# A change to a kernel

A Trainium2 kernel in raw Bass. Each change is traced through the code before it is run; then its result is given, and at the end why.

## The inputs

From the reference program:

~~~python
kernel_name = 'mk_sandwich_d1_jaxref_r8_4e29d8'
~~~

The reference program's inputs, by name, type and shape:

~~~text
L0_attn_x: float32 [16, 512, 128]
L0_attn_ln_w: float32 [4, 128]
L0_attn_ln_b: float32 [4, 128]
L0_attn_log_dt: float32 [4, 128]
L0_attn_A_re_log: float32 [4, 128, 32]
L0_attn_A_im: float32 [4, 128, 32]
L0_attn_C_re: float32 [4, 128, 32]
L0_attn_C_im: float32 [4, 128, 32]
L0_attn_D_skip: float32 [4, 128]
L0_attn_W_out: float32 [4, 256, 128]
L0_attn_b_out: float32 [4, 256]
L0_ffn_w1: float32 [8, 512, 128]
L0_ffn_w2: float32 [8, 128, 256]
L0_ffn_router_w: float32 [8, 128]
~~~

## The kernel

This version passes the check below. Parts that the changes do not touch are left out, as marked.

~~~python
import concourse.bass as bass
from concourse import mybir
from contextlib import ExitStack
P = 128
NL, H, N = 4, 128, 32
B, L = 16, 512
J = L // P
TILES = J * B
CHUNK = 16
CHUNKS = TILES // CHUNK
PART = 8
NORMS = TILES // PART
QUADS = TILES // 4
DVE_TILES = 1
FIRST_DVE_TILES = 2
NORMS_BEFORE = QUADS * (4 - FIRST_DVE_TILES) + (NL - 1) * QUADS * (4 - DVE_TILES)
# ... lines 17 to 29 stand in the diff
XTS = [(2 * P * tiles + E * (XP - 1)) // XP for _, tiles in SEGMENTS]
FIRSTS = [sum(XTS[:g]) for g in range(SEGS)]
EXPERT_TILES = sum(XTS)
MOST_X = max(XTS)
UNROLL = 4
# ... lines 35 to 40 stand in the diff
SLOTS = 12
# ... lines 42 to 49 stand in the diff
KPAD = 128
KROW = KPAD + L
EPS = 1e-5
F32 = mybir.dt.float32
F16 = mybir.dt.float16
# ... lines 55 to 63 left out
Z_SCALE = 1024.0
K_SCALE = 8192.0
W_SCALE = 256.0
I_SCALE = 16.0
# ... lines 68 to 72 left out
class Steps:
    def __init__(self, eng, sem, base=0):
        self.eng, self.sem, self.base, self.n = eng, sem, base, 0
    def done(self, ins):
        ins.then_inc(self.sem, 1)
# ... lines 78 to 125 stand in the diff
    y_sorted = [nc.dram_tensor(f"y_sorted{g}", [XTS[g] * XP, H], F32) for g in range(SEGS)]
    ctx = ExitStack()
    with ctx:
        def sb(name, shape):
            return ctx.enter_context(nc.sbuf_tensor(name, shape, F32))
        def sem(name):
            return ctx.enter_context(nc.semaphore(name))
        psum = ctx.enter_context(nc.psum_tensor("bank", [P, 8, 512], F32))
        bank = [psum[:, i, :] for i in range(8)]
# ... lines 135 to 158 left out
        ident = sb("ident", [P, P])
# ... lines 160 to 179 left out
        def var_part(p):
            return var[:, p % 2 * PART:(p % 2 + 1) * PART]
        def gate_of(q):
            return psum[:, q % 2 * 2:q % 2 * 2 + 2, :].rearrange("p b (t n) -> p (b t) n", t=2)[:, :, H:2 * H]
# ... lines 184 to 190 stand in the diff
            return buf[:, :, :].rearrange("p c t -> p (c t)")[:, quads[0] * 4:(quads[-1] + 1) * 4]
        par = ln_tmp[:, 4:12, :]
        sm = sb("sm", [P, 16, H])
        d_row = glu_work[:].rearrange("p a b n -> p (a b n)").rearrange("p (h b) -> p h b", h=H)
# ... lines 195 to 223 left out
        at = [0]
        def part(n, *dims):
            piece = toep_flat[:, at[0]:at[0] + n]
            at[0] += n
# ... lines 228 to 235 stand in the diff
        w1_row = toep_flat[:, 0:E * WE].bitcast(F16).rearrange("p (k m) -> p k m", k=2)
        w2_row = toep_flat[:, E * WE:E * WE + E * 2 * H].bitcast(F16)
        equal, left = (part(MOST_CHOICE * E).rearrange("p (t e) -> p t e", e=E) for _ in range(2))
        found = part(MOST_CHOICE).rearrange("p (t o) -> p t o", o=1)
        logits = part(TILES * E).rearrange("p (t e) -> p t e", e=E)
# ... lines 241 to 249 stand in the diff
        slot = part(2 * TILES).bitcast(U32).rearrange("p (k t) -> p k t", k=2)
        eps_of = part(TILES)
        slot_f = part(2 * MOST).rearrange("p (k t) -> p k t", k=2)
        hot_of = part(2 * MOST_CHOICE * E).rearrange("p (k t e) -> p k t e", k=2, e=E)
        place = part(MOST * E).rearrange("p (t e) -> p t e", e=E)
        n_tiles, ends, base = (part(E) for _ in range(3))
        past = part(MOST_X * E).rearrange("p (i e) -> p i e", e=E)
        owner_f = part(MOST_X)
        at[0] = -(-at[0] // 4) * 4
        owner_of = part(EXPERT_TILES).bitcast(I32)
        mask = part(MOST_CHOICE * E // 2).bitcast(BF16).rearrange("p (t e) -> p t e", e=E)
        below = part(P // 2).bitcast(BF16)
        all_ones = part(P // 2).bitcast(BF16)
        xT_dense = part(DENSE_PAIRS * XP).bitcast(F16).rearrange("p (s n) -> p s n", s=DENSE_PAIRS)
        dense_sum = part(4 * len(DENSE) * H).rearrange("p (t h) -> p t h", h=H)
        dense_lead, dense_gate = (part(4 * len(DENSE) * E).rearrange("p (t e) -> p t e", e=E) for _ in range(2))
        tile_no = part(MOST_X)
# ... lines 267 to 272 stand in the diff
                return dense_sum[:, at_d:at_d + n, :]
            c, at_c = divmod(t, CHUNK)
            buf, at_t = (z_tok, ybuf)[c // 2], c % 2 * 2 * CHUNK + k * CHUNK + at_c
            return buf[:, at_t:at_t + n, :]
# ... lines 277 to 305 left out
        s_x2, s_z2, s_z2T, s_z2sb = sem("x_reloaded"), sem("z2_ready"), sem("z2T_psum"), sem("z2T_ready")
# ... lines 307 to 309 left out
        s_logits, s_lread, s_mask = sem("logits"), sem("logits_read"), sem("mask_ready")
        s_prefix, s_slots, s_mc = sem("prefix_psum"), sem("slots_ready"), sem("moe_const")
        s_fill = sem("sorted_zeroed")
        s_ew = [sem(f"expert_weights{i}") for i in range(3)]
        s_scat = [sem(f"scattered{g}") for g in range(SEGS)]
        s_gath = [sem(f"gathered{i}") for i in range(len(PIECES))]
        s_xt = [sem(f"x_tile_loaded{k}") for k in range(RING)]
        s_whi, s_wlo = sem("weights_high"), sem("weights_low")
        s_yt = [sem(f"expert_y_stored{k}") for k in range(RING)]
        s_xT, s_xThi, s_xTsb, s_hid, s_silu, s_inner = (sem("xT_psum"), sem("xT_high"), sem("xT_ready"),
                                                        sem("hidden_psum"), sem("silu_done"), sem("inner_ready"))
        s_ihi, s_ilo, s_yps, s_yout = (sem("inner_high"), sem("inner_low"), sem("expert_y_psum"), sem("expert_y_ready"))
        s_dhi, s_dlow, s_dlead, s_dexp, s_acc = (sem("dense_high"), sem("dense_low"), sem("dense_logits_less_top"),
                                                 sem("dense_exp"), sem("dense_sums"))
# ... lines 324 to 334 left out
        def _(sp):
# ... lines 336 to 406 left out
            sp.wait_ge(s_wlo, 1)
            sp.dma_start(stage[2], w2.rearrange("p e c n -> p e (c n)")).then_inc(s_ew[2], 16)
            def rows(buf, n):
                return buf[n * XP:(n + 1) * XP, :].rearrange("(p t) h -> p (t h)", t=2)
            def load(n):
                g = [n >= first for first in FIRSTS].count(True) - 1
                if n == FIRSTS[g]:
                    sp.wait_ge(s_scat[g], 16 * 2 * SEGMENTS[g][1])
                if n >= RING:
                    sp.wait_ge(s_xT, n - RING + 1)
                sp.dma_start(x_tile[:, n % RING].rearrange("p t h -> p (t h)"),
# ... lines 418 to 431 stand in the diff
                sp.dma_start(out[:, tiles, :], hres[:, tiles, :]).then_inc(s_out, 16)
            sp.wait_ge(s_out, 16 * len(PIECES))
        @block.gpsimd
        def _(pool):
            nc.gpsimd.memset(ln_tmp[:, 0:4, :], 0.0).then_inc(s_const, 1)
            nc.gpsimd.iota(iota[:, 0:NB], pattern=[[1, NB]], base=0, channel_multiplier=0,
                           allow_small_or_imprecise_dtypes=True).then_inc(s_iota, 1)
            nc.gpsimd.memset(ident[:, :], 0.0).then_inc(s_sel, 1)
# ... lines 440 to 450 left out
            nc.gpsimd.affine_select(out=ident[:, :], in_=ident[:, :], compare_op=ALU.not_equal, fill=1.0,
                                    base=0, pattern=[[-1, P]], channel_multiplier=1).then_inc(s_sel, 1)
            nc.gpsimd.affine_select(out=d_sel[:, :, 0:1], in_=d_sel[:, :, 0:1], compare_op=ALU.not_equal, fill=1.0,
                                    base=0, pattern=[[-N, NL], [0, 1]], channel_multiplier=1).then_inc(s_sel, 1)
# ... lines 455 to 461 left out
            def moments_of(steps, quads, stats, sums, diff, m2, s_in):
                n = len(quads) * 4
                first = quads[0] % 4 * 4
# ... lines 465 to 502 left out
            nc.gpsimd.affine_select(out=below, in_=all_ones, compare_op=ALU.is_gt, fill=0.0,
                                    base=0, pattern=[[1, P]], channel_multiplier=-1).then_inc(s_mc, 1)
            last_layer = Steps(pool, s_moment, (NL - 1) * MOMENT_STEPS)
            def h_moments(u):
                pool.wait_ge(s_bn, (NL - 1) * TILES + (PAIRS[u][-1] + 1) * 4)
                moments_of(last_layer, PAIRS[u], stats, sums, diff, m2, s_norm_in)
# ... lines 509 to 531 stand in the diff
                if g == 0 and from_dma == 0:
# ... lines 533 to 539 stand in the diff
            def gather(i):
                first, n = PIECES[i]
                g = [first >= start for start, _ in SEGMENTS].count(True) - 1
# ... lines 543 to 552 stand in the diff
            h_moments(0)
            h_moments(1)
            for u in range(2, 6):
                h_moments(u)
                z2_moments(u - 2)
            h_moments(6)
            scatter(0, 0, 4)
            h_moments(7)
# ... lines 561 to 567 stand in the diff
                gather(i)
        @block.scalar
        def _(act):
# ... lines 571 to 575 left out
            A(sm[:, 3, :], sm[:, 1, :], ACT.Tanh, scale=0.5).then_inc(s_exp1, 1)
            for a in range(NA):
                A(p_mag[:, :, a], sm[:, 1, :], ACT.Exp, scale=float(NB * a)).then_inc(s_pmag_done, 1)
            for b in range(NB):
                A(q_mag[:, :, b], sm[:, 1, :], ACT.Exp, scale=float(b)).then_inc(s_qmag_done, 1)
# ... lines 581 to 583 left out
            A(sm[:, 6, :], sm[:, 4, :], ACT.Sin, scale=0.5).then_inc(s_e2, 1)
            A(sm[:, 7, :], sm[:, 4, :], ACT.Abs).then_inc(s_act, 1)
            act.wait_ge(s_pcyc, 2)
            A(p_sin, p_ang, ACT.Sin, scale=-TURN).then_inc(s_ptrig, 1)
            act.wait_ge(s_act, 1)
            A(sm[:, 8, :], sm[:, 7, :], ACT.Sin, bias=half_pi[:, 0:1], scale=-1.0).then_inc(s_e2, 1)
# ... lines 590 to 592 left out
            A(p_cnt, p_ang, ACT.Sin, bias=half_pi[:, 0:1], scale=-TURN).then_inc(s_ptrig, 1)
            act.wait_ge(s_qcyc, 1)
            A(q_im, q_ang, ACT.Sin, scale=TURN).then_inc(s_qtrig, 1)
# ... lines 596 to 598 left out
            A(q_re, q_ang, ACT.Sin, bias=half_pi[:, 0:1], scale=-TURN).then_inc(s_qtrig, 1)
            def block(g):
                act.wait_ge(s_kps, g + 1)
                for layer in range(NL):
                    rows = slice(layer * N, (layer + 1) * N)
                    for k, src in ((0, cp_re), (1, cp_im)):
                        A(cp_blk[rows, g % 2, k, :, layer, :], src[rows, g * 16:(g + 1) * 16, :],
                          ACT.Copy).then_inc(s_blk, 1)
# ... lines 607 to 697 left out
            def high_weights(i):
# ... lines 699 to 701 left out
                A(pair_of[i][:, 0], stage[i], ACT.Copy, scale=W_SCALE).then_inc(s_whi, 1)
            def normalize_h(q):
                act.wait_ge(s_norm_in, CHUNKS + (NL - 1) * len(UNITS) + q // 2 + 1)
# ... lines 705 to 707 left out
                for k in range(4):
                    A(unit_bufs[q % len(unit_bufs)][:, k, :], hres[:, q * 4 + k, :], ACT.Identity,
                      scale=rstd_q[:, k:k + 1], bias=shift_q[:, k:k + 1]).then_inc(s_norm, 1)
            def normalize_z2(q):
# ... lines 712 to 716 left out
                for k in range(4):
                    A(ybuf[:, q * 4 + k, :], hres[:, q * 4 + k, :], ACT.Identity,
                      scale=rstd_q[:, k:k + 1], bias=shift_q[:, k:k + 1]).then_inc(s_z2, 1)
            def z2T_copy(q):
                act.wait_ge(s_z2T, q + 1)
                if q in DENSE:
                    pairs = slice(2 * DENSE.index(q), 2 * DENSE.index(q) + 2)
                    A(xT_dense[:, pairs, 0:XP], bank[4].rearrange("p (s n) -> p s n", s=2), ACT.Copy, scale=2.0 * Z_SCALE).then_inc(s_dhi, 1)
                if q - 2 in DENSE:
                    act.wait_ge(s_dlow, DENSE.index(q - 2) + 1)
                A(z2T[:, q % 2, :], bank[4], ACT.Copy).then_inc(s_z2sb, 1)
            for q in range(QUADS + 10):
# ... lines 729 to 732 left out
                if q in WEIGHT_STEPS:
                    high_weights(WEIGHT_STEPS.index(q))
                if q >= 10:
                    z2T_copy(q - 10)
                if 4 <= q < QUADS + 4:
                    normalize_h(q - 4)
                if 9 <= q < QUADS + 9:
# ... lines 740 to 777 stand in the diff
                act.wait_ge(s_last_in, i + 1)
                for t in range(first, first + n):
                    y1 = y_of(0, t)[:, 0, :]
                    A(y1, y1, ACT.Identity, scale=all_tiles(rstd_of)[:, t:t + 1],
                      bias=all_tiles(shift_of)[:, t:t + 1]).then_inc(s_last, 1)
        @block.tensor
        def _(pe):
            MM = nc.tensor.matmul
            pe.wait_ge(s_same, NL)
            pe.wait_ge(s_bound_in, 1)
            MM(bank[2][:, 0:H], same_layer, sm[:, 0, :], start=True, stop=True).then_inc(s_bound, 1)
            pe.wait_ge(s_pw, 1)
            pe.wait_ge(s_sel, 5)
            nc.tensor.transpose(bank[3][:, 0:P], sm[:, 0, :], ident[:, :]).then_inc(s_pwT, 1)
            pe.sem_inc(s_kps, 2)
            pe.wait_ge(s_dpad, 1)
            pe.wait_ge(s_qready, 2)
            with pe.Fori(0, 4) as g2:
                for s in range(2):
# ... lines 797 to 800 left out
                    for c in range(16):
                        for k, q in ((0, q_re), (1, q_im)):
                            last = MM(bank[s][0:NL * NA, c * NB:(c + 1) * NB],
# ... lines 804 to 806 left out
                    last.then_inc(s_kps, 1)
            pe.wait_ge(s_ones, 1)
            pe.sem_inc(s_conv, GROUPS)
            pe.wait_ge(s_wts, 16 * 2)
            def convolve(layer):
                pe.wait_ge(s_z, (layer + 1) * QUADS)
                for g in range(GROUPS):
# ... lines 814 to 823 left out
                    last.then_inc(s_conv, 1)
# ... lines 825 to 862 left out
            def z2_transpose(q):
# ... lines 864 to 866 left out
                for t in range(4):
                    last = nc.tensor.transpose(bank[4][:, t * P:(t + 1) * P], ybuf[:, q * 4 + t, :], ident[:, :])
                last.then_inc(s_z2T, 1)
            def route(q):
                c = CHOICE_OF[q]
                pe.wait_ge(s_z2sb, q + 1)
                if q * 4 == CHOICES[c][0] and c > 0:
                    pe.wait_ge(s_lread, c)
                for t in range(4):
                    at_t = (q * 4 + t - CHOICES[c][0]) * E
                    last = MM(bank[5][:, at_t:at_t + E], z2T[:, q % 2, t * P:(t + 1) * P], router_sb[:, :],
                              start=True, stop=True)
                if q in LAST_QUADS:
                    last.then_inc(s_logits, 1)
            def count(c):
                pe.wait_ge(s_mc, 6)
                pe.wait_ge(s_mask, c + 1)
                if c > 0:
                    pe.wait_ge(s_slots, c)
                n = SEGMENTS[c][1]
                skip = SEGMENTS[c][0] - CHOICES[c][0]
                ranks = counts_bank(c)[:, 0:n * E]
                MM(ranks, below, mask[:, skip:skip + n].rearrange("p t e -> p (t e)"), start=True, stop=False)
                for t in range(n - 1):
                    MM(ranks[:, (t + 1) * E:].rearrange("p (t e) -> p t e", e=E), all_ones,
                       mask[:, skip + t:skip + t + 1, :].to_broadcast([P, n - 1 - t, E]), start=False, stop=(t == n - 2))
                for t in range(n):
                    last = MM(counts_bank(c)[:, n * E:n * E + E], all_ones, mask[:, skip + t, :],
                              start=(t == 0), stop=(t == n - 1))
                last.then_inc(s_prefix, 1)
            forward(0)
            for q in range(QUADS + 10):
                if q + 1 < QUADS:
                    forward(q + 1)
                if q >= 10:
                    z2_transpose(q - 10)
                if q < QUADS:
# ... lines 904 to 982 stand in the diff
            TT, STT, TS = V.tensor_tensor, V.scalar_tensor_tensor, V.tensor_scalar
            dve.sem_inc(s_ksb, 2)
            dve.sem_inc(s_glu, 2)
            st = Steps(dve, s_dve)
            def turn_off(out, ang, cnt):
                st.done(TS(cnt, ang, 1.0 / TWO_PI, ROUND, ALU.mult, ALU.add))
                st.after()
                st.done(TS(cnt, cnt, ROUND, None, ALU.subtract))
                st.after()
                st.done(STT(out, cnt, -TWO_PI_HI, ang, ALU.mult, ALU.add))
# ... lines 993 to 1019 left out
            def first_moments(i):
# ... lines 1021 to 1023 left out
                moments(st, lambda k: hres[:, c * CHUNK + k, :], mean_of[:, c], i if i > 0 else None,
                        scale=Z_SCALE if which == "h" else 1.0)
            def first_shift(c):
                dve.wait_ge(s_rstd, c + 1)
                STT(shift_of[:, c], mean_of[:, c], -1.0, rstd_of[:, c], ALU.mult, ALU.mult).then_inc(s_h_in, 1)
# ... lines 1029 to 1333 left out
            def choose(c):
                first, n = CHOICES[c]
                tiles = slice(first, first + n)
                def wide(v):
                    return v.to_broadcast([P, n, E])
                if c == 0:
                    dve.wait_ge(s_mc, 6)
                dve.wait_ge(s_logits, c + 1)
                V.tensor_copy(logits[:, tiles, :], bank[5][:, 0:n * E].rearrange("p (t e) -> p t e", e=E)).then_inc(s_lread, 1)
                dve.wait_ge(s_lread, c + 1)
                values = logits[:, tiles, :]
                if c > 0:
                    dve.wait_ge(s_prefix, c)
                equal_c, found_c = equal[:, 0:n], found[:, 0:n]
                for k in range(2):
                    best, hot = top[:, k, tiles].unsqueeze(2), hot_of[:, k, 0:n]
                    st.done(V.tensor_reduce(best, values, AX.X, ALU.max))
                    st.after()
                    st.done(TT(equal_c, values, wide(best), ALU.is_equal))
                    st.after()
                    st.done(TT(equal_c, equal_c, rank.unsqueeze(1).to_broadcast([P, n, E]), ALU.mult))
                    st.after()
                    st.done(V.tensor_reduce(found_c, equal_c, AX.X, ALU.max))
                    st.after()
                    st.done(TT(hot, equal_c, wide(found_c), ALU.is_equal))
                    st.after()
                    if k == 0:
                        st.done(STT(left[:, 0:n], hot, -1e30, values, ALU.mult, ALU.add))
                        st.after()
                        values = left[:, 0:n]
                TT(mask[:, 0:n], hot_of[:, 0, 0:n], hot_of[:, 1, 0:n], ALU.add).then_inc(s_mask, 1)
                for d, q in enumerate(DENSE):
                    if DENSE_CHOICES[d] == c:
                        quad, quad_d = slice(4 * q, 4 * q + 4), slice(4 * d, 4 * d + 4)
                        TT(dense_lead[:, quad_d], logits[:, quad, :],
                           top[:, 0, quad].unsqueeze(2).to_broadcast([P, 4, E]), ALU.subtract).then_inc(s_dlead, 1)
                        dve.wait_ge(s_mask, c + 1)
                        st.done(V.tensor_copy(dense_gate[:, quad_d], mask[:, 4 * q - first:4 * q - first + 4]))
# ... lines 1372 to 1380 left out
            def leads():
                TT(logits, logits, top[:, 0, :].unsqueeze(2).to_broadcast([P, TILES, E]), ALU.subtract).then_inc(s_lead, 1)
                TT(top[:, 1, :], top[:, 1, :], top[:, 0, :], ALU.subtract).then_inc(s_lead, 1)
# ... lines 1384 to 1388 left out
            def places(g):
                (first, tiles), xt = SEGMENTS[g], XTS[g]
                skip = first - CHOICES[g][0]
                hot_g = hot_of[:, :, skip:skip + tiles]
                dve.wait_ge(s_prefix, g + 1)
                count = counts_bank(g)[:, tiles * E:tiles * E + E]
                st.done(TS(n_tiles, count, 1.0 / XP, (XP - 1.0) / XP - 0.5 + 0.5 / XP, ALU.mult, ALU.add))
                st.after()
                st.done(TS(n_tiles, n_tiles, ROUND, None, ALU.add))
                st.after()
                st.done(TS(n_tiles, n_tiles, ROUND, None, ALU.subtract))
                st.after()
                st.done(V.tensor_tensor_scan(ends, ones8, n_tiles, 0.0, ALU.mult, ALU.add))
                st.after()
                st.done(TT(base, ends, n_tiles, ALU.subtract))
                st.done(TT(past[0:1, 0:xt], tile_no[0:1, 0:xt].unsqueeze(2).to_broadcast([1, xt, E]),
                           ends[0:1].unsqueeze(1).to_broadcast([1, xt, E]), ALU.is_ge))
                st.after()
                st.done(TS(base, base, float(XP), None, ALU.mult))
                st.done(V.tensor_reduce(owner_f[0:1, 0:xt].unsqueeze(2), past[0:1, 0:xt], AX.X, ALU.add))
                st.after()
                st.done(TS(owner_of[0:1, FIRSTS[g]:FIRSTS[g] + xt], owner_f[0:1, 0:xt], E - 1.0, float(WE), ALU.min, ALU.mult))
                ranks = counts_bank(g)[:, 0:tiles * E].rearrange("p (t e) -> p t e", e=E)
                st.done(TT(place[:, 0:tiles], ranks, base.unsqueeze(1).to_broadcast([P, tiles, E]), ALU.add))
                st.after()
                for k in range(2):
                    st.done(TT(hot_g[:, k], hot_g[:, k], place[:, 0:tiles], ALU.mult))
                st.after()
                for k in range(2):
                    st.done(V.tensor_reduce(slot_f[:, k, 0:tiles].unsqueeze(2), hot_g[:, k], AX.X, ALU.add))
                st.after()
                V.tensor_copy(slot[:, :, first:first + tiles], slot_f[:, :, 0:tiles]).then_inc(s_slots, 1)
            for q in range(QUADS + 13):
                if 1 <= q <= QUADS:
                    glu(q - 1)
                    residual(q - 1)
                if q - 1 in WEIGHT_STEPS:
                    low_weights(WEIGHT_STEPS.index(q - 1))
                if 5 <= q < QUADS + 5:
# ... lines 1428 to 1478 stand in the diff
                for k in range(n):
                    st.done(V.bn_stats(stats[:, k, :], y_of(0, first + k)[:, 0, :]))
                if i == 0:
                    token_sums()
                st.after()
                st.done(TT(mean_i, stats[:, 0:n, 1], stats[:, 0:n, 4], ALU.add))
                st.done(TT(diff[:, 0:n], stats[:, 0:n, 1], stats[:, 0:n, 4], ALU.subtract))
# ... lines 1486 to 1494 left out
            def last_shift(i):
                first, n = PIECES[i]
# ... lines 1497 to 1500 left out
                STT(shift_i, mean_i, -1.0, rstd_i, ALU.mult, ALU.mult).then_inc(s_last_in, 1)
            def result(i):
                first, n = PIECES[i]
                tiles = slice(first, first + n)
                dve.wait_ge(s_last, sum(count for _, count in PIECES[:i + 1]))
                TT(hres[:, tiles, :], y_of(0, first, n), hres[:, tiles, :], ALU.add).then_inc(s_res, 1)
# ... lines 1507 to 1514 left out
def kernel(**inputs):
# ... lines 1516 to 1528 left out
    for name, a in zip(_NAMES, laid):
        a = np.ascontiguousarray(a)
        arrays[f"in_{name}"] = a
        args.append(nc.dram_tensor(f"in_{name}", a.shape, mybir.dt.from_np(a.dtype), kind="ExternalInput").ap())
    args.append(nc.dram_tensor("out_0", (P, TILES, H), F32, kind="ExternalOutput").ap())
# ... lines 1534 to 1537 left out
~~~

## The check

Each version is built for the chip and then run in the instruction-level simulator with its race detector on. The run must end, and the outputs must be finite and agree with the reference within bounds. A version can fail by a data race, a semaphore race, a deadlock, NaN or inf, wrong values, a read of memory that it has not written, or a refusal by the build. The simulator fills memory that was never written with NaN and refuses most reads of bytes that still belong to an earlier tile.

## Change 1, to the kernel above

~~~diff
--- before.py
+++ after.py
@@ -17,13 +17,13 @@
 PAIRS = [range(q, q + 2) for q in range(0, QUADS, 2)]
 UNITS = [range(q, q + 2) for q in range(0, QUADS - 2, 2)] + [range(QUADS - 2, QUADS - 1), range(QUADS - 1, QUADS)]
 E, I = 8, 256
-CHOICES = ((0, 12), (12, 20), (32, 16), (48, 16))
+CHOICES = ((0, 12), (12, 24), (36, 20), (56, 8))
 LAST_QUADS = [(first + n) // 4 - 1 for first, n in CHOICES]
 CHOICE_OF = [c for c, (_, n) in enumerate(CHOICES) for _ in range(n // 4)]
 MOST_CHOICE = max(n for _, n in CHOICES)
-DENSE = (3,)
+DENSE = (3, 14, 15)
 DENSE_CHOICES = [CHOICE_OF[q] for q in DENSE]
-SEGMENTS = ((0, 12), (16, 16), (32, 16), (48, 16))
+SEGMENTS = ((0, 12), (16, 20), (36, 20))
 SEGS = len(SEGMENTS)
 MOST = max(n for _, n in SEGMENTS)
 XP = 2 * P
@@ -35,6 +35,10 @@
 RING = 4
 DENSE_PAIRS = 2 * len(DENSE)
 DENSE_STEPS = E * DENSE_PAIRS
+CHOOSE_AT, PLACE_AT = [], []
+for _c, _q in enumerate(LAST_QUADS):
+    CHOOSE_AT.append(max([_q + 10] + PLACE_AT[-1:]))
+    PLACE_AT.append(CHOOSE_AT[-1] + 2)
 NA, NB = 16, 32
 GROUP = 4
 GROUPS = H // GROUP
@@ -42,8 +46,8 @@
 TOEP_SLOTS = SLOTS + 3
 WORK_SLOTS = 8
 Z2_BY_DVE = 2
-GATHERED = [(0, 12), (16, 16), (32, 16), (48, 8), (56, 4), (60, 2), (62, 2)]
-PIECES = [(4 * q, 4) for q in DENSE] + GATHERED
+GATHERED = [(0, 12), (16, 16), (32, 4), (36, 12), (48, 8)]
+PIECES = GATHERED + [(4 * q, 4) for q in DENSE]
 assert sum(n for _, n in PIECES) == TILES
 WEIGHT_STEPS = (19, 20, 22)
 SUM_GROUP, TURN_GROUP, BIAS_LAG = 5, 9, 11
@@ -78,48 +82,50 @@
         self.n += 1
     def after(self):
         self.eng.wait_ge(self.sem, self.base + self.n)
-LOOPED = 4
-TURNS = (EXPERT_TILES - 1 - LOOPED) // UNROLL
+EARLY = 4
+LOOPED = 8
+TURNS = (EXPERT_TILES - 6 - LOOPED) // UNROLL + 1
 LAST_STEPS = LOOPED + TURNS * UNROLL
-STEPS = DENSE_STEPS + EXPERT_TILES
-assert DENSE_STEPS % UNROLL == 0 and (EXPERT_TILES - LOOPED) % UNROLL == 0
-DENSE_LOOPED = 2
-LEAD = 1
+STEPS = EXPERT_TILES + DENSE_STEPS
+LATE = 4
+BURSTS = (4, 4, 3, 2)
 class Step:
     def __init__(self, at, turn=None):
         self.at, self.turn = at, turn
     def __add__(self, d):
         return Step(self.at + d, self.turn)
-    def div(self, base, d, per_turn=UNROLL):
-        there = (self.at - base) // d
+    def div(self, d, per_turn=UNROLL):
+        there = self.at // d
         return there if self.turn is None else self.turn * (per_turn // d) + there
-    def n(self, base=0):
-        return self.div(base, 1)
     @property
-    def tile(self):
-        return self.n(DENSE_STEPS)
+    def n(self):
+        return self.div(1)
+    @property
+    def pair(self):
+        return self.div(2)
+    @property
+    def is_sorted(self):
+        return 0 <= self.at < EXPERT_TILES
     @property
     def dense(self):
-        return 0 <= self.at < DENSE_STEPS
+        return EXPERT_TILES <= self.at < STEPS
     @property
-    def is_sorted(self):
-        return DENSE_STEPS <= self.at < STEPS
-def tile_steps(eng, step, dense_loop):
-    n = 0
-    if dense_loop:
-        for n in range(DENSE_LOOPED):
-            step(Step(n))
-        with eng.Fori(0, DENSE_STEPS // UNROLL - 1) as i:
-            for n in range(DENSE_LOOPED, DENSE_LOOPED + UNROLL):
-                step(Step(n, i))
-        n = DENSE_LOOPED + DENSE_STEPS - UNROLL
-    for n in range(n, DENSE_STEPS + LOOPED):
-        step(Step(n))
+    def dense_at(self):
+        quad, rest = divmod(self.at - EXPERT_TILES, 2 * E)
+        return rest // 2, 2 * quad + rest % 2
+    @property
+    def is_step(self):
+        return 0 <= self.at < STEPS
+def two(s, is_one):
+    return [s + d for d in range(2) if is_one(s + d)]
+def cycles(eng, cycle):
+    for s in range(-EARLY, LOOPED, 2):
+        cycle(Step(s))
     with eng.Fori(0, TURNS) as i:
-        for n in range(DENSE_STEPS + LOOPED, DENSE_STEPS + LOOPED + UNROLL):
-            step(Step(n, i))
-    for n in range(DENSE_STEPS + LAST_STEPS, STEPS + 2):
-        step(Step(n))
+        for s in range(LOOPED, LOOPED + UNROLL, 2):
+            cycle(Step(s, i))
+    for s in range(LAST_STEPS, STEPS + LATE, 2):
+        cycle(Step(s))
 def build(nc, x, a_re_log, a_im, c_re, c_im, log_dt, d_skip, ln_w, ln_b, w_out, b_rows, w1, w2, router, out):
     kd = nc.dram_tensor("kernels_dram", [NL, H, KROW, 2], F16)
     z_sorted = [nc.dram_tensor(f"z_sorted{g}", [(XTS[g] + XTS[g] % 2) * XP, H], F32) for g in range(SEGS)]
@@ -184,7 +190,7 @@
         def value_of(q):
             return psum[:, q % 2 * 2:q % 2 * 2 + 2, :].rearrange("p b (t n) -> p (b t) n", t=2)[:, :, 0:H]
         def counts_bank(c):
-            return bank[6 + c % 2] if c < CHUNKS - 1 else bank[1]
+            return bank[6 + c % 2]
         def all_tiles(buf):
             return buf[:, :, :].rearrange("p c t -> p (c t)")
         def tiles_of(buf, quads):
@@ -228,8 +234,9 @@
             return piece
         w1_16 = part(E * 2 * I).bitcast(F16).rearrange("p (k e n) -> p k e n", k=2, e=E)
         w2_16 = part(E * 2 * H).bitcast(F16).rearrange("p (e k n) -> p k e n", k=2, e=E)
+        tiles_in_out = part(E // 2 * 2 * I)
         stage = [sm[:, :, :].rearrange("p a h -> p (a h)").rearrange("p (e n) -> p e n", e=E // 2),
-                 part(E // 2 * 2 * I).rearrange("p (e n) -> p e n", e=E // 2),
+                 tiles_in_out.rearrange("p (e n) -> p e n", e=E // 2),
                  sm[:, :, :].rearrange("p a h -> p (a h)").rearrange("p (e n) -> p e n", e=E)]
         pair_of = [w1_16[:, :, 0:E // 2], w1_16[:, :, E // 2:E], w2_16]
         WE = 2 * I
@@ -241,9 +248,9 @@
         top = part(2 * TILES).rearrange("p (k t) -> p k t", k=2)
         total = part(TILES)
         z2T = part(1024).rearrange("p (s n) -> p s n", s=2)
-        x_tile = part(RING * 2 * H).rearrange("p (s t h) -> p s t h", s=RING, t=2)
-        xT = part(2 * XP).bitcast(F16).rearrange("p (s n) -> p s n", s=2)
-        y_tile = part(RING * 2 * H).rearrange("p (s n) -> p s n", s=RING)
+        x_tile = tiles_in_out[:, 0:RING * 2 * H].rearrange("p (s t h) -> p s t h", s=RING, t=2)
+        y_tile = tiles_in_out[:, RING * 2 * H:2 * RING * 2 * H].rearrange("p (s n) -> p s n", s=RING)
+        xT = part(RING * XP).bitcast(F16).rearrange("p (s n) -> p s n", s=RING)
         tile_work = glu_work[:].rearrange("p a b n -> p (a b n)").rearrange("p (s n) -> p s n", n=I // P * XP)
         gate_act, inner = tile_work[:, 0:2], tile_work[:, 2:4]
         inner16 = tile_work[:, 4:8].bitcast(F16).rearrange("p s (k n) -> p s k n", k=2)
@@ -267,6 +274,8 @@
         ones8 = part(E)
         rank = part(E)
         assert at[0] <= WORK_SLOTS * GROUP * L, at[0]
+        def y_psum(s):
+            return bank[6 + s.at // 2 % 2][:, s.at % 2 * 2 * H:(s.at % 2 + 1) * 2 * H]
         def y_of(k, t, n=1):
             if t // 4 in DENSE:
                 at_d = DENSE.index(t // 4) * 4 + t % 4
@@ -418,14 +427,17 @@
                              rows(z_sorted[g], n - FIRSTS[g])).then_inc(s_xt[n % RING], 16)
             def store(n):
                 g = [n >= first for first in FIRSTS].count(True) - 1
-                sp.wait_ge(s_yout, n + 1)
+                sp.wait_ge(s_yout, n // 2 + 1)
                 sp.dma_start(rows(y_sorted[g], n - FIRSTS[g]), y_tile[:, n % RING, :]).then_inc(s_yt[n % RING], 16)
-            LAG = 3
-            for n in range(EXPERT_TILES + RING + LAG):
-                if n < EXPERT_TILES:
-                    load(n)
-                if n >= RING + LAG:
-                    store(n - RING - LAG)
+            sp.wait_ge(s_wlo, 2)
+            LAG = 12
+            for n in range(0, EXPERT_TILES + LAG + 1, 2):
+                for tile in (n, n + 1):
+                    if tile < EXPERT_TILES:
+                        load(tile)
+                for tile in (n - LAG, n - LAG + 1):
+                    if 0 <= tile < EXPERT_TILES:
+                        store(tile)
             for i, (first, n) in enumerate(PIECES):
                 tiles = slice(first, first + n)
                 sp.wait_ge(s_res, i + 1)
@@ -509,23 +521,13 @@
             def z2_moments(u):
                 pool.wait_ge(s_bn2, (PAIRS[u][-1] + 1) * 4)
                 moments_of(last_layer, PAIRS[u], z2_stats, z2_sums, z2_diff, z2_m2, s_z2_in)
-            transfers = [0]
-            def in_step(stored=None):
-                d = transfers[0]
-                transfers[0] += 1
-                if d < 36:
-                    if d % 3 == 0:
-                        pool.wait_ge(s_z2T, min(6 + d // 3, QUADS))
-                    return
-                if stored is None:
-                    step, second = (d - 36) // 2 - LEAD, d % 2
-                else:
-                    step, second = stored
-                if 0 < step < STEPS:
-                    if second == 0:
-                        pool.wait_ge(s_hid, step)
-                    else:
-                        pool.wait_ge(s_yps, step - 1)
+            transfers, burst, left = [0], [0], [0]
+            def in_burst(size, most):
+                if left[0] == 0:
+                    burst[0] += 1
+                    pool.wait_ge(s_hid, min(2 * burst[0], most))
+                    left[0] = size
+                left[0] -= 1
             def scatter(g, from_dma=0, to_dma=None):
                 first, n = SEGMENTS[g]
                 pool.wait_ge(s_slots, g + 1)
@@ -533,7 +535,11 @@
                     pool.wait_ge(s_fill, 16 * SEGS)
                 for i in range(from_dma, 2 * n if to_dma is None else to_dma):
                     k, t = i // n, first + i % n
-                    in_step()
+                    if transfers[0] >= 36:
+                        in_burst(BURSTS[0] if g == 1 else BURSTS[1], (FIRSTS[g] - 6) // 2 * 2 + 2)
+                    elif transfers[0] % 3 == 0:
+                        pool.wait_ge(s_z2T, min(6 + transfers[0] // 3, QUADS))
+                    transfers[0] += 1
                     nc.gpsimd.indirect_dma_start(
                         out=z_sorted[g][:, :], out_offset=bass.IndirectOffsetOnAxis(ap=slot[:, k, t:t + 1], axis=0),
                         in_=ybuf[:, t, :], in_offset=None).then_inc(s_scat[g], 16)
@@ -543,10 +549,10 @@
                 if first == SEGMENTS[g][0]:
                     for m in range(RING):
                         pool.wait_ge(s_yt[m], 16 * len(range(m, FIRSTS[g] + XTS[g], RING)))
+                    burst[0] = max(burst[0], (FIRSTS[g] + XTS[g]) // 2 + 3)
                 for k in range(2):
                     for t in range(first, first + n):
-                        i_g = 2 * (first - SEGMENTS[g][0]) + k * n + t - first
-                        in_step((DENSE_STEPS + FIRSTS[g] + XTS[g] + 2 + i_g // 2, i_g % 2) if 0 < g < SEGS - 1 else None)
+                        in_burst(BURSTS[3] if g == SEGS - 1 else BURSTS[2], STEPS)
                         nc.gpsimd.indirect_dma_start(
                             out=y_of(k, t)[:, 0, :], out_offset=None, in_=y_sorted[g][:, :],
                             in_offset=bass.IndirectOffsetOnAxis(ap=slot[:, k, t:t + 1], axis=0)).then_inc(s_gath[i], 16)
@@ -561,7 +567,7 @@
             scatter(0, 4)
             for g in range(1, SEGS):
                 scatter(g)
-            for i in range(len(DENSE), len(PIECES)):
+            for i in range(len(GATHERED)):
                 if PIECES[i][0] == SEGMENTS[-1][0]:
                     for g, (_, n) in enumerate(SEGMENTS):
                         pool.wait_ge(s_scat[g], 16 * 2 * n)
@@ -740,38 +746,49 @@
                     normalize_z2(q - 9)
             act.wait_ge(s_dlead, len(DENSE))
             A(dense_lead, dense_lead, ACT.Exp, scale=2.0).then_inc(s_dexp, 1)
-            def xT_high(n, at):
-                act.wait_ge(s_xT, n + 1)
-                if at >= 2:
-                    act.wait_ge(s_hid, n + DENSE_STEPS - 1)
-                A(xT[:, at % 2, 0:XP], bank[at % 2][:, 0:XP], ACT.Copy, scale=2.0 * Z_SCALE).then_inc(s_xThi, 1)
-            def step(s):
-                k = s.at % 4
-                if s.at < STEPS:
-                    act.wait_ge(s_hid, s.n() + 1)
-                    A(gate_act[:, k % 2, :], bank[2 + k % 2 * 2][:, :], ACT.Silu,
-                      scale=1.0 / (Z_SCALE * W_SCALE)).then_inc(s_silu, 1)
-                done = s + -2
-                if done.is_sorted:
-                    m = done.at % RING
-                    act.wait_ge(s_yps, done.n() + 1)
-                    if s.turn is not None or done.at >= DENSE_STEPS + RING:
-                        act.wait_ge(s_yt[m], done.div(DENSE_STEPS, RING) * 16)
-                    A(y_tile[:, m, :], bank[6 + m % 2][:, 0:2 * H], ACT.Copy,
-                      scale=1.0 / (I_SCALE * W_SCALE)).then_inc(s_yout, 1)
-                ahead = s + 2
-                if ahead.is_sorted:
-                    xT_high(ahead.tile, ahead.at - DENSE_STEPS)
-                if s.at < STEPS:
-                    if s.dense and s.at >= 4:
-                        act.wait_ge(s_yps, s.n() - 3)
-                    act.wait_ge(s_inner, s.n() + 1)
-                    A(inner16[:, k, 0, :], inner[:, k % 2, :], ACT.Copy,
-                      scale=I_SCALE / (Z_SCALE * W_SCALE)).then_inc(s_ihi, 1)
-            tile_steps(act, step, False)
             act.wait_ge(s_lead, 2)
             A(logits, logits, ACT.Exp, scale=2.0).then_inc(s_lexp, 1)
             A(top[:, 1, :], top[:, 1, :], ACT.Exp, scale=2.0).then_inc(s_lexp, 1)
+            def silu(s):
+                act.wait_ge(s_hid, s.n + 1)
+                A(gate_act[:, s.at % 2, :], bank[2 + s.at % 2 * 2][:, :], ACT.Silu,
+                  scale=1.0 / (Z_SCALE * W_SCALE)).then_inc(s_silu, 1)
+            def inner_high(s):
+                act.wait_ge(s_inner, s.n + 1)
+                A(inner16[:, s.at % 4, 0, :], inner[:, s.at % 2, :], ACT.Copy,
+                  scale=I_SCALE / (Z_SCALE * W_SCALE)).then_inc(s_ihi, 1)
+            def xT_high(tiles):
+                first, n = tiles[0], len(tiles)
+                m = first.at % RING
+                if first.at >= RING:
+                    act.wait_ge(s_hid, (first + (n - RING)).n)
+                act.wait_ge(s_xT, (first + n).n)
+                A(xT[:, m:m + n, 0:XP], bank[m // 2].rearrange("p (s n) -> p s n", s=2)[:, 0:n], ACT.Copy,
+                  scale=2.0 * Z_SCALE).then_inc(s_xThi, 1)
+            def y_out(tiles):
+                first, n = tiles[0], len(tiles)
+                m = first.at % RING
+                if first.at >= RING:
+                    for j in range(n):
+                        act.wait_ge(s_yt[m + j], first.div(RING) * 16)
+                A(y_tile[:, m:m + n, :], bank[6 + m // 2].rearrange("p (s n) -> p s n", s=2)[:, 0:n], ACT.Copy,
+                  scale=1.0 / (I_SCALE * W_SCALE)).then_inc(s_yout, 1)
+            def cycle(s):
+                steps = two(s, lambda t: t.is_step)
+                for t in steps:
+                    silu(t)
+                ahead = two(s + EARLY, lambda t: t.is_sorted)
+                if ahead:
+                    xT_high(ahead)
+                if steps and s.at >= LATE:
+                    act.wait_ge(s_yps, (s + (len(steps) - LATE)).n)
+                for t in steps:
+                    inner_high(t)
+                done = two(s + -LATE, lambda t: t.is_sorted)
+                if done:
+                    act.wait_ge(s_yps, (s + (2 - LATE)).n)
+                    y_out(done)
+            cycles(act, cycle)
             for i, (first, n) in enumerate(PIECES):
                 act.wait_ge(s_var, 2 * CHUNKS + i + 1)
                 A(all_tiles(rstd_of)[:, first:first + n], var[:, 0:n], ACT.Sqrt).then_inc(s_root, 1)
@@ -904,79 +921,77 @@
                     weights(q)
                 if 10 <= q:
                     route(q - 10)
-                    for c in range(SEGS - 1):
-                        if q == max(LAST_QUADS[c] + 11, 14):
+                    for c in range(SEGS):
+                        if q == max(CHOOSE_AT[c] + 1, 14):
                             count(c)
             pe.wait_ge(s_wlo, 3)
             pe.wait_ge(s_dlow, len(DENSE))
-            pe.wait_ge(s_lread, CHUNKS)
+            pe.wait_ge(s_lread, len(CHOICES))
             pe.wait_ge(s_z2sb, QUADS)
-            pe.wait_ge(s_slots, SEGS - 1)
+            pe.wait_ge(s_slots, SEGS)
             PARTS = ((0, 0), (0, 1), (1, 0))
             def transpose_in(s):
-                k = s.at % RING
-                if s.at == DENSE_STEPS + 1:
-                    pe.wait_ge(s_slots, SEGS)
-                pe.wait_ge(s_xt[k], (s.div(DENSE_STEPS, RING) + 1) * 16)
+                m = s.at % RING
+                pe.wait_ge(s_xt[m], (s.div(RING) + 1) * 16)
                 for t in range(2):
-                    last = nc.tensor.transpose(bank[k % 2][:, t * P:(t + 1) * P], x_tile[:, k, t, :], ident[:, :])
+                    at_t = (m % 2 * 2 + t) * P
+                    last = nc.tensor.transpose(bank[m // 2][:, at_t:at_t + P], x_tile[:, m, t, :], ident[:, :])
                 last.then_inc(s_xT, 1)
             experts = {}
             def owners(s, behind, ahead):
                 _, values = nc.values_load_multi_w_load_instructions(
-                    owner_of[0:1, bass.ds(s.tile - behind, behind + ahead)], engines=(mybir.EngineType.PE,), min_val=0,
+                    owner_of[0:1, bass.ds((s + -behind).n, behind + ahead)], engines=(mybir.EngineType.PE,), min_val=0,
                     max_val=(E - 1) * WE, skip_runtime_bounds_check_because="the owner is the minimum with E - 1, times WE")
                 for j in range(behind + ahead):
                     experts[s.at - behind + j] = values[j]
             def expert_of(s):
-                return s.div(0, DENSE_PAIRS) * WE if s.dense else experts[s.at]
-            def step(s):
-                k = s.at % 4
-                if (s + 1).is_sorted:
-                    transpose_in(s + 1)
-                if s.at < STEPS:
-                    at_tile = s.at - DENSE_STEPS
-                    if at_tile == 0:
-                        owners(s, 0, LOOPED)
-                    elif at_tile == LOOPED:
-                        owners(s, LOOPED, UNROLL)
-                    elif at_tile == LAST_STEPS:
-                        owners(s, LOOPED, EXPERT_TILES - LAST_STEPS)
-                    e = expert_of(s)
-                    if s.dense:
-                        xT_s = xT_dense[:, s.at % DENSE_PAIRS]
-                    else:
-                        xT_s = xT[:, k % 2]
-                        pe.wait_ge(s_xTsb, s.tile + 1)
-                    if s.at >= 2:
-                        pe.wait_ge(s_inner, s.n() - 1)
-                    for piece in range(2 * I // P):
-                        out = bank[2 + k % 2 * 2 + piece // 2]
-                        for i, (pw, px) in enumerate(PARTS):
-                            last = MM(out[:, piece % 2 * XP:(piece % 2 + 1) * XP],
-                                      w1_row[:, pw, bass.ds(e + piece * P, P)],
-                                      xT_s[:, px * XP:(px + 1) * XP], start=(i == 0), stop=(i == 2))
-                    last.then_inc(s_hid, 1)
-                done = s + -2
-                if done.at >= 0:
-                    m = done.at % 4
-                    e = expert_of(done)
-                    pe.wait_ge(s_ilo, done.n() + 1)
-                    if done.at < DENSE_STEPS + 2:
-                        pe.wait_ge(s_acc, done.n() + 3)
-                    else:
-                        pe.wait_ge(s_yout, done.tile - 1)
-                    for t in range(2):
-                        for piece in range(I // P):
-                            for i, (px, pw) in enumerate(PARTS):
-                                at_tok = piece * XP + t * P
-                                last = MM(bank[6 + m % 2][:, t * H:(t + 1) * H], inner16[:, m, px, at_tok:at_tok + P],
-                                          w2_row[:, bass.ds(e + (pw * 2 + piece) * H, H)],
-                                          start=(piece == 0 and i == 0), stop=(piece == 1 and i == 2))
-                    last.then_inc(s_yps, 1)
-                if s.at == 1:
-                    count(CHUNKS - 1)
-            tile_steps(pe, step, True)
+                return experts[s.at] if s.is_sorted else s.dense_at[0] * WE
+            def weights_at(s, at, n):
+                e = expert_of(s)
+                return slice(e + at, e + at + n) if s.dense else bass.ds(e + at, n)
+            def first_product(s):
+                xT_s = xT[:, s.at % RING] if s.is_sorted else xT_dense[:, s.dense_at[1]]
+                if s.at >= 2:
+                    pe.wait_ge(s_inner, (s + -1).n)
+                for piece in range(2 * I // P):
+                    out = bank[2 + s.at % 2 * 2 + piece // 2]
+                    for i, (pw, px) in enumerate(PARTS):
+                        last = MM(out[:, piece % 2 * XP:(piece % 2 + 1) * XP],
+                                  w1_row[:, pw, weights_at(s, piece * P, P)],
+                                  xT_s[:, px * XP:(px + 1) * XP], start=(i == 0), stop=(i == 2))
+                last.then_inc(s_hid, 1)
+            def second_product(s):
+                pe.wait_ge(s_ilo, (s + 1).n)
+                if s.at % 2 == 0 and s.at >= 4:
+                    for before in (s + -4, s + -3):
+                        if before.is_sorted:
+                            pe.wait_ge(s_yout, before.pair + 1)
+                        else:
+                            pe.wait_ge(s_acc, before.at - EXPERT_TILES + 1)
+                for t in range(2):
+                    for piece in range(I // P):
+                        for i, (px, pw) in enumerate(PARTS):
+                            at_tok = piece * XP + t * P
+                            last = MM(y_psum(s)[:, t * H:(t + 1) * H], inner16[:, s.at % 4, px, at_tok:at_tok + P],
+                                      w2_row[:, weights_at(s, (pw * 2 + piece) * H, H)],
+                                      start=(piece == 0 and i == 0), stop=(piece == 1 and i == 2))
+                last.then_inc(s_yps, 1)
+            def cycle(s):
+                if s.at in (0, 4):
+                    owners(s, 0, 4)
+                elif s.at == LOOPED:
+                    owners(s, LATE, UNROLL)
+                elif s.at == LAST_STEPS:
+                    owners(s, LATE, EXPERT_TILES - LAST_STEPS)
+                if s.is_sorted:
+                    pe.wait_ge(s_xTsb, s.pair + 1)
+                for t in two(s + EARLY, lambda t: t.is_sorted):
+                    transpose_in(t)
+                for t in two(s + -LATE, lambda t: t.is_step):
+                    second_product(t)
+                for t in two(s, lambda t: t.is_step):
+                    first_product(t)
+            cycles(pe, cycle)
         @block.vector
         def _(dve):
             V = nc.vector
@@ -1428,51 +1443,60 @@
                     add_x(q - 5)
                     if q - 5 in range(Z2_BY_DVE * 4 + 3, QUADS, 4):
                         z2_moments((q - 5) // 4)
-                if q - 10 in LAST_QUADS:
-                    choose(LAST_QUADS.index(q - 10))
-                if q - 12 in LAST_QUADS[:-1]:
-                    places(LAST_QUADS.index(q - 12))
+                if q in PLACE_AT[:SEGS]:
+                    places(PLACE_AT.index(q))
+                if q in CHOOSE_AT:
+                    choose(CHOOSE_AT.index(q))
                 if q - 11 in DENSE:
                     dense_low(DENSE.index(q - 11))
             gates()
-            dve.sem_inc(s_acc, 4)
-            def xT_low(n, k):
-                dve.wait_ge(s_xThi, n + 1)
-                STT(xT[:, k % 2, XP:2 * XP], bank[k % 2][:, 0:XP], 2.0 * Z_SCALE, xT[:, k % 2, 0:XP], ALU.mult, ALU.subtract).then_inc(s_xTsb, 1)
+            leads()
+            def gated(s):
+                dve.wait_ge(s_silu, s.n + 1)
+                if s.at >= 2:
+                    dve.wait_ge(s_ilo, (s + -1).n)
+                TT(inner[:, s.at % 2, :], bank[3 + s.at % 2 * 2][:, :], gate_act[:, s.at % 2, :], ALU.mult).then_inc(s_inner, 1)
+            def inner_low(s):
+                dve.wait_ge(s_ihi, s.n + 1)
+                STT(inner16[:, s.at % 4, 1, :], inner[:, s.at % 2, :], I_SCALE / (Z_SCALE * W_SCALE),
+                    inner16[:, s.at % 4, 0, :], ALU.mult, ALU.subtract).then_inc(s_ilo, 1)
+            def xT_low(tiles):
+                first, n = tiles[0], len(tiles)
+                m = first.at % RING
+                dve.wait_ge(s_xThi, first.pair + 1)
+                STT(xT[:, m:m + n, XP:2 * XP], bank[m // 2].rearrange("p (s n) -> p s n", s=2)[:, 0:n], 2.0 * Z_SCALE,
+                    xT[:, m:m + n, 0:XP], ALU.mult, ALU.subtract).then_inc(s_xTsb, 1)
             def accumulate(s):
-                e, pair = s.at // DENSE_PAIRS, s.at % DENSE_PAIRS
-                dve.wait_ge(s_yps, s.at + 1)
+                (e, pair), d = s.dense_at, s.at - EXPERT_TILES
+                dve.wait_ge(s_yps, min(s.pair * 2 + 2, STEPS))
+                if s.pair * 2 < EXPERT_TILES:
+                    dve.wait_ge(s_yout, s.pair + 1)
                 if e > 0:
-                    dve.wait_ge(s_acc, 4 + s.at - DENSE_PAIRS + 1)
+                    dve.wait_ge(s_acc, d - 1)
                 for t in range(2):
                     tile = dense_sum[:, 2 * pair + t, :]
-                    last = STT(tile, bank[6 + s.at % 2][:, t * H:(t + 1) * H], dense_gate[:, 2 * pair + t, e:e + 1], tile, ALU.mult, ALU.add)
+                    last = STT(tile, y_psum(s)[:, t * H:(t + 1) * H], dense_gate[:, 2 * pair + t, e:e + 1], tile, ALU.mult, ALU.add)
                 last.then_inc(s_acc, 1)
-            def step(s):
-                k = s.at % 4
-                if (s + 1).is_sorted:
-                    xT_low((s + 1).tile, k + 1)
-                if (s + -3).dense:
-                    accumulate(s + -3)
-                if 1 <= s.at < STEPS + 1:
-                    dve.wait_ge(s_ihi, s.n())
-                    STT(inner16[:, (k - 1) % 4, 1, :], inner[:, (k - 1) % 2, :], I_SCALE / (Z_SCALE * W_SCALE),
-                        inner16[:, (k - 1) % 4, 0, :], ALU.mult, ALU.subtract).then_inc(s_ilo, 1)
-                if s.at < STEPS:
-                    dve.wait_ge(s_silu, s.n() + 1)
-                    if s.at >= 2:
-                        dve.wait_ge(s_ilo, s.n() - 1)
-                    TT(inner[:, k % 2, :], bank[3 + k % 2 * 2][:, :], gate_act[:, k % 2, :], ALU.mult).then_inc(s_inner, 1)
-                if s.at == DENSE_STEPS - 2:
-                    places(SEGS - 1)
-                    leads()
-            tile_steps(dve, step, False)
+            def cycle(s):
+                steps = two(s, lambda t: t.is_step)
+                for t in steps:
+                    gated(t)
+                ahead = two(s + EARLY, lambda t: t.is_sorted)
+                if ahead:
+                    xT_low(ahead)
+                for t in steps:
+                    inner_low(t)
+                for t in two(s + -LATE, lambda t: t.dense):
+                    accumulate(t)
+            cycles(dve, cycle)
             def weighted_sum(i):
                 first, n = PIECES[i]
                 mean_i = all_tiles(mean_of)[:, first:first + n]
-                if i >= len(DENSE):
+                if i < len(GATHERED):
                     dve.wait_ge(s_gath[i], 16 * 2 * n)
-                for t in range(first, first + n) if i >= len(DENSE) else ():
+                else:
+                    dve.wait_ge(s_acc, (i - len(GATHERED) + 1) * 2 * E)
+                for t in range(first, first + n) if i < len(GATHERED) else ():
                     y1, y2 = (y_of(k, t)[:, 0, :] for k in range(2))
                     st.done(STT(y1, y2, top[:, 1, t:t + 1], y1, ALU.mult, ALU.add))
                 st.after()
~~~

### Trace

1. The hunks in order.
- CHOICES, DENSE = (3, 14, 15), three SEGMENTS: sizes of all `part` pieces.
- CHOOSE_AT, PLACE_AT; PIECES with the dense quads last.
- `Step`, `cycles`: two steps per cycle, sorted steps first.
- `counts_bank`: banks 6, 7.
- `x_tile`, `y_tile` placed in `tiles_in_out` (stage[1]); `xT` has four slots.
- `y_psum`: half of bank 6 or 7.
- SP: wait on `s_wlo`, LAG = 12, stores by pair.
- Pool: `in_burst` on `s_hid`.
- ACT, PE, DVE step loops rewritten; `leads` and the Exps moved ahead; `weighted_sum` waits on `s_acc`.

2. Constants. XTS = (24·128+2040)//256 = 19, then (5120+2040)//256 = 27 twice. FIRSTS = [0, 19, 46], EXPERT_TILES = 73, DENSE_STEPS = 48, STEPS = 121. TURNS = 59//4+1 = 15, LAST_STEPS = 68. The loop covers cycles 8 to 66; its furthest `ahead` tile is 71, still sorted. LAST_QUADS = [2, 8, 13, 15], CHOOSE_AT = [12, 18, 23, 25], PLACE_AT = [14, 20, 25, 27].

3. Space. Growth in words: equal/left 64, found 4, slot_f 8, hot_of 64, place 32, past 32, owner_f and tile_no 8, mask 16, xT_dense 1024, dense_sum 1024, lead/gate 128, xT 512: about 2920. Removed: 2048 for x_tile and y_tile, and 15 for owner_of (old total 19+23·3 = 88). Net about +860 words. The old total: 4096+2048+2048 weights, logits 512, z2T 1024, tiles 2048, xT 512, dense 1088, small pieces about 1500: near 14900. The new total is near 15750 against 8·4·512 = 16384, a margin of about 2.5 KiB. Itemised small pieces, new: equal/left 384, found 24, top 128, total 64, slot 128, eps 64, slot_f 40, hot_of 384, place 160, 24, past 216, owner_f 27, owner_of 73, mask 96, below/all_ones 128, tile_no 27, 16 = 1983. Large: 8192+512+1024+1024+1536+1536+192 = 14016. The sum is 15999 plus at most 3 padding words, 64008 of 65536 bytes. The assert holds. `counts_bank` needs 168 of 512 columns.

4. Choose, count, places. PE `count(c)` falls at q = 14, 19, 24. DVE: choose(0) 12, places(0) 14, choose(1) 18, places(1) 20, choose(2) 23, places(2) then choose(3) at 25. choose(3) overwrites `hot_of` after places(2) on the same engine; the first `hot` write follows four `st.after()` waits, which cover the reduces of places(2). `mask` is guarded by `s_prefix >= 3`. `route(14)` at q = 24 waits `s_lread >= 3`, given at DVE q = 23. No cycle in the printed lines. `dense_low` and `gates` are left out.

5. Aliasing of stage[1]. SP waits `s_wlo >= 2` before the first load; the body of `low_weights` is left out. `y_tile` is written after `s_yps`, which follows PE's `s_wlo >= 3`.

6. SP order: load(n), load(n+1), store(n-12), store(n-11). Does ACT need a store that SP issues too late? `y_out` of tile t, in cycle t+4, waits `s_yt` for the store of t-4, issued at n = t+8. load(t+8), load(t+9) wait `s_xT >= t+6`: tiles t+4, t+5, transposed by PE in cycle t. That cycle's second products need `s_yout` of tile t-8 only. Resolved. At segment starts load(19) waits `s_scat[1] >= 640`. Scatter 1 waits at most `s_hid >= (19-6)//2*2+2 = 14`, PE cycle 12. It needs loads to 17, and `s_yout` of pair 2 (ACT cycle 8, stores 0, 1 issued at n = 12); `s_inner` and `s_ilo` come from ACT cycles up to 12, and ACT cycle 10 needs stores 2, 3 (n = 14). All precede n = 18. Scatter 2: most = 42, PE cycle 40, loads to 45, stores up to tile 31 (n = 42). Reachable before load(46). Actual waits are lower: 32 transfers of 24+40 past index 36 are 28, seven bursts reaching 14; 40 transfers give ten more bursts, up to 34.

7. Odd tail, tile 72 alone. `xT_high([72])` waits `s_hid >= 69`; bank 0 was last read by the pair 68, 69, covered by PE's `s_xTsb` wait in cycle 68. `s_xThi` count 37 = pair 36 + 1. `y_out([72])` in cycle 76 waits `s_yps >= 74`, so step 73's write to bank 6 has ended. `accumulate(73)` waits `s_yout >= 37`, separating DVE from ACT on bank 6. Step 76 waits `s_yout >= 37` and `s_acc >= 1`. Closed.

8. Dense pairs. Steps 74, 75 share bank 7; `accumulate` waits `s_yps >= 76`. Step 78 waits `s_acc >= 2, 3`. Step 120: min(122, 121) = 121, in cycle 124 < STEPS + LATE = 125. `d - 1` covers d-2, same quad, previous expert. `weighted_sum` waits 16, 32, 48. The zeroing of `dense_sum` is left out.

9. `inner16[:, s%4]`. ACT writes slots of s, s+1 after `s_yps >= s-2`, which covers readers s-4, s-3. DVE's low half follows `s_ihi`. `gate_act`: silu(s) waits `s_hid >= s+1`; first_product(s) waited `s_inner >= s-1`, the reader gated(s-2). Banks 2 and 4 were read by silu(s-2), before gated(s-2). `inner` is guarded by `s_ilo >= s-1`. All ordered.

10. `xT` low half: DVE writes after `s_xThi`, which follows `s_hid >= first-2`, covering first-4, first-3. Bank m//2: transposes of s+4, s+5 follow `s_xTsb >= s.pair+1`, the last readers. PE cycles -4 and -2 write banks 0, 1 after `s_z2sb >= 16` and `s_slots`.

11. `owners`. Cycle 0 loads `owner_of[0:4]` after `s_slots >= 3`. Is the TS that writes `owner_of` ordered? Two `st.after()` precede the `s_slots` copy. In the loop, owners(8, 4, 4) reloads 4..11 plus 4i; second products use at 4..7, first products 8..11. At 68 it reloads 64..72. Correct.

12. Semaphore waits on DMAs. `s_xt[m]` and `s_yt[m]` have one transfer in flight per slot: the next load follows `s_xT`, the next store follows `s_yout`, which follows ACT's `s_yt` wait. Pool waits `s_yt[m]` for segment 0 only after scatter 2, for 16·len(range(m, 19, 4)) = 80, 80, 80, 64. Later stores may already be in flight; store n+4 is issued only after ACT saw store n land, so the count cannot be met early. Gather bursts: 24/3, 32/3 and so on; burst restarts at 12, 26, 39; the highest is about 39+20 = 59, `s_hid >= 118` ≤ 121. PE does not depend on gathers. Gathers overwrite ybuf/z_tok: tiles 32..35 map to ybuf[0:4] and ybuf[16:20], gathered in piece 2 (first = 32) before the `s_scat` waits at first == 36. These transfers are ordered through `s_yt`: stores of segments 0 and 1 follow loads that waited `s_scat[0]`, `s_scat[1]`, the readers of ybuf tiles 0..11 and 16..35. Closed.

13. Moved `leads`: overwrites `logits` after choose(3), whose dense `TT` reads `logits` with `s_dlead`; `gates()` lies between and is left out, presumably waiting `s_dexp`, which the printed lines cannot confirm. `top[:,1]` and `logits` writes from choose(3) are covered by earlier waits.

14. Weighing. No certain fault appears in the printed lines. The possible ones are a race of `leads` or the stage[1] alias, decided by unprinted lines. The riskiest new access is the shared bank 6 at steps 72, 73, closed by `dve.wait_ge(s_yout, s.pair + 1)` and `act.wait_ge(s_yps, (s + (2 - LATE)).n)`. The forecast is a pass.

Verdict before the run: it passes the check (chance of passing: 66 in 100).

### Result

The version passed the check. It also gave the right result on a Trainium2 chip.

## Why change 1 passed

A near version failed with a data race:

~~~text
PsumBankConflict: PSUM bank conflict (core 0): Activation READ(bank) and the earlier PE WRITE(bank) both use PSUM bank 6, partitions 0-31, and nothing orders them: the earlier instruction is PE instruction #5382 and engine Activation is only synchronized with PE instructions through #5366.
Prior Instruction I-7758 :  PE Matmult out=[dt.float32@bank_set+3456:[[4096, 128], [1, 128]]] in=[dt.float16@toep_set:R[PE_tmp_7742][[49152, 128], [1, 128]], dt.float16@glu_work_set+7040:[[8192, 128], [1, 128]]] start_tensor_calc=False stop_tensor_calc=True tile_size=(128, 128) tile_position=(0, 0)  update:S[expert_y_psum]++1
[cut]
~~~

From that version to this one:

~~~diff
--- before.py
+++ after.py
@@ -276,5 +276,5 @@
         assert at[0] <= WORK_SLOTS * GROUP * L, at[0]
         def y_psum(s):
-            return bank[6 + s.at % 2][:, s.at // 2 % 2 * 2 * H:(s.at // 2 % 2 + 1) * 2 * H]
+            return bank[6 + s.at // 2 % 2][:, s.at % 2 * 2 * H:(s.at % 2 + 1) * 2 * H]
         def y_of(k, t, n=1):
             if t // 4 in DENSE:
@@ -768,9 +768,9 @@
             def y_out(tiles):
                 first, n = tiles[0], len(tiles)
-                m, half = first.at % RING, first.at // 2 % 2
+                m = first.at % RING
                 if first.at >= RING:
                     for j in range(n):
                         act.wait_ge(s_yt[m + j], first.div(RING) * 16)
-                A(y_tile[:, m:m + n, :], psum[:, 6:6 + n, half * 2 * H:(half + 1) * 2 * H], ACT.Copy,
+                A(y_tile[:, m:m + n, :], bank[6 + m // 2].rearrange("p (s n) -> p s n", s=2)[:, 0:n], ACT.Copy,
                   scale=1.0 / (I_SCALE * W_SCALE)).then_inc(s_yout, 1)
             def cycle(s):
@@ -787,5 +787,5 @@
                 done = two(s + -LATE, lambda t: t.is_sorted)
                 if done:
-                    act.wait_ge(s_yps, (done[-1] + 1).n)
+                    act.wait_ge(s_yps, (s + (2 - LATE)).n)
                     y_out(done)
             cycles(act, cycle)
@@ -963,9 +963,10 @@
             def second_product(s):
                 pe.wait_ge(s_ilo, (s + 1).n)
-                before = s + -4
-                if before.is_sorted:
-                    pe.wait_ge(s_yout, before.pair + 1)
-                elif before.dense:
-                    pe.wait_ge(s_acc, before.at - EXPERT_TILES + 1)
+                if s.at % 2 == 0 and s.at >= 4:
+                    for before in (s + -4, s + -3):
+                        if before.is_sorted:
+                            pe.wait_ge(s_yout, before.pair + 1)
+                        else:
+                            pe.wait_ge(s_acc, before.at - EXPERT_TILES + 1)
                 for t in range(2):
                     for piece in range(I // P):
@@ -1468,5 +1469,7 @@
             def accumulate(s):
                 (e, pair), d = s.dense_at, s.at - EXPERT_TILES
-                dve.wait_ge(s_yps, s.at + 1)
+                dve.wait_ge(s_yps, min(s.pair * 2 + 2, STEPS))
+                if s.pair * 2 < EXPERT_TILES:
+                    dve.wait_ge(s_yout, s.pair + 1)
                 if e > 0:
                     dve.wait_ge(s_acc, d - 1)
~~~

The most fragile place is the reuse of PSUM banks 6 and 7 by the second products. The deciding rule comes from the Trainium skill, "PSUM — Partial Sum Buffer": two engines on one bank and quadrant at once collide even at disjoint columns, so the guard goes by bank.

The near version used `bank[6 + s.at % 2]` with the pair choosing the half, so every pair wrote both banks. `y_out` read `psum[:, 6:6 + n, half * 2 * H:(half + 1) * 2 * H]` after waiting only for its own pair. PE waited only for the reader of `s + -4`, so the next pair's write into the other half of bank 6 was unordered against that read. The message matches: Activation READ against PE Matmult I-7758, offset 3456 = 6·512 + 384, the upper half of bank 6, which in that version only a step with `s.at % 4 == 2` writes; the first such case is step 2 against `y_out` of tiles 0, 1.

Now `bank[6 + s.at // 2 % 2]` gives each pair a whole bank. The reader waits for both writes, `act.wait_ge(s_yps, (s + (2 - LATE)).n)`, and PE reuses the bank only after `for before in (s + -4, s + -3)`. For the mixed pair 72, 73, `dve.wait_ge(s_yout, s.pair + 1)` separates DVE from ACT; the near version lacked it under a mapping that put 72 and 73 in different banks, and no run removes it alone from this version.

The trace in hindsight. Steps 7 and 8 decided it by ordering banks 6 and 7, though neither names the one-bank-per-pair mapping in `y_psum` as the protection in steady state.

Step 3 is right that `counts_bank` needs at most 20·8 + 8 = 168 columns, but its first estimate is false: the old small pieces are 1770 words, not about 1500, so the new total is the itemised 15999, not near 15750, and the margin is about 1.5 KiB, not 2.5 KiB. Step 6 is false in "32 transfers" and in "Actual waits are lower" for scatter 1: 28 transfers make seven bursts that reach the cap of 14 itself. It also overstates the need for `s_inner` and `s_ilo`, which come from ACT cycles up to 10, not 12. Step 11 miscounts: three `st.after()` lie between the write of `owner_of` and the `s_slots` copy, not two. Step 12's "highest is about 39+20 = 59" has the right end by a false route: `max(burst[0], ...)` leaves the count at 17, 26 and 40, not 12, 26 and 39, and two transfers are left of the last burst of three, so 40 + 38/2 = 59, wait 118. None of these slips changes a conclusion.

Steps 4, 5, 8 and 13 rested on left-out lines (`dense_low`, `gates`, `low_weights`, zeroing of `dense_sum`). The pass and the chip result settle those doubts for this run.

To carry over. When two results are packed into halves of PSUM banks, check for each reader that every PE write to the same bank, in either half, is ordered before or after it, including the next pair's write and an odd tail.
